# A change to a kernel

A Trainium2 kernel in raw Bass. Each change is traced through the code before it is run; then its result is given, and at the end why.

## The inputs

From the reference program:

~~~python
kernel_name = 'mk_seq_preln_d1_jaxref_r2_7df2fe'
_drawn_inputs = setup_inputs
def setup_inputs(seed: int=0):
    np.random.seed(seed)
    _w = jnp.asarray
    def _L0_attn_setup():
        import jax, jax.numpy as jnp
        import numpy as np
        from jax import lax
        N_EMBD = 512
        N_HEAD = 16
        HEAD_DIM = N_EMBD // N_HEAD
        EPS = 1e-06
        B, T = (4, 1024)
        def _feature_map(x):
            return jax.nn.elu(x) + 1.0
        key = jax.random.key(seed)
        ks = jax.random.split(key, 5)
        scale = 1.0 / np.sqrt(N_EMBD)
        return {'x': jax.random.normal(ks[0], (B, T, N_EMBD), jnp.float32), 'W_attn': jax.random.normal(ks[1], (N_EMBD, 3 * N_EMBD), jnp.float32) * scale, 'b_attn': jax.random.normal(ks[2], (3 * N_EMBD,), jnp.float32) * 0.01, 'W_proj': jax.random.normal(ks[3], (N_EMBD, N_EMBD), jnp.float32) * scale, 'b_proj': jax.random.normal(ks[4], (N_EMBD,), jnp.float32) * 0.01}
    _L0_attn_in = _L0_attn_setup()
    def _L0_ffn_setup():
        import jax, jax.numpy as jnp
        import numpy as np
        FP8_MAX = 448.0
        SCALE = 1.0
        _FP8_DTYPE = getattr(jnp, 'float8_e4m3fn', jnp.float16)
        def quantize_e4m3(t, scale):
            return jnp.clip(t / scale, -FP8_MAX, FP8_MAX).astype(_FP8_DTYPE)
        key = jax.random.key(seed)
        kx, kw = jax.random.split(key)
        B, N, C, F = (8, 2048, 512, 512)
        x = jax.random.normal(kx, (B, N, C), dtype=jnp.float32)
        weight = jax.random.normal(kw, (F, C), dtype=jnp.float32) * 0.02
        bias = jnp.zeros((F,), dtype=jnp.float32)
        return {'x': x, 'weight': weight, 'bias': bias}
    _L0_ffn_in = _L0_ffn_setup()
    _d = {'L0_attn_x': _L0_attn_in['x'], 'L0_attn_W_attn': _L0_attn_in['W_attn'], 'L0_attn_b_attn': _L0_attn_in['b_attn'], 'L0_attn_W_proj': _L0_attn_in['W_proj'], 'L0_attn_b_proj': _L0_attn_in['b_proj'], 'L0_ffn_weight': _L0_ffn_in['weight'], 'L0_ffn_bias': _L0_ffn_in['bias']}
    _x0 = _d['L0_attn_x']
    _d['L0_attn_x'] = jax.random.normal(jax.random.fold_in(jax.random.key(seed), 1), (8, 1024, 512), dtype=_x0.dtype)
    del _x0
    return _d
def setup_inputs(seed=0):
    import zlib
    import numpy as np
    out = dict(_drawn_inputs(seed))
    spreads = {'L0_ffn_bias': (0.0, 0.1)}
    factors = {'L0_attn_b_attn': 4.521, 'L0_attn_b_proj': 4.684}
    for name, (base, spread) in spreads.items():
        noise = np.random.default_rng([zlib.crc32(name.encode()), seed]).standard_normal(out[name].shape)
        drawn = base * np.exp(spread * noise) if base else spread * noise
        out[name] = jnp.asarray(drawn.astype(out[name].dtype))
    for name, factor in factors.items():
        out[name] = (out[name] * factor).astype(out[name].dtype)
    return out
~~~

## The kernel

This version passes the check below. Parts that the changes do not touch are left out, as marked.

~~~python
from contextlib import ExitStack
import concourse.bass as bass
from concourse import mybir
ALU = mybir.AluOpType
ACT = mybir.ActivationFunctionType
AX = mybir.AxisListType
F32 = mybir.dt.float32
F32R = mybir.dt.float32r
F16 = mybir.dt.float16
BF16 = mybir.dt.bfloat16
F8 = mybir.dt.float8e4
I32 = mybir.dt.int32
D = 512
B = 8
T = 1024
P = 128
NT = B * T // P
NB = NT // 4
PER = T // P
LN_EPS = 1e-5
DEN_EPS = 1e-6
NX = 14
NR = 3
ORDER = (0, 4, 1, 5, 2, 6, 3, 7, 8, 9, 10, 11)
ORDER_0 = (0, 1, 2, 3, 4, 5, 6, 7, 8, 9, 10, 11)
FEATURES = (0, 4, 1, 5, 2, 6, 3, 7)
FEATURES_0 = (0, 1, 2, 3, 4, 5, 6, 7)
XB_ORDER = (*(m for n in range(8) for m in (n + 8, n)), *range(16, NT))
def qkv_count(j, i):
    return 12 * j + (ORDER if j else ORDER_0).index(i) + 1
def phi_count(j, i):
    return 8 * j + (FEATURES if j else FEATURES_0).index(i) + 1
def xb_count(m):
    return XB_ORDER.index(m) + 1
def state_count(n):
    return n + 1 - (n + 1) // PER
def tail(n):
    return n >= NT - 4
def dve_heads(n):
    return 3 if tail(n) else 1
def masked_dve(n, h):
    return n + 1 if not tail(n) else NT - 4 + 3 * (n - NT + 4) + h + 1
def masked_act(n, h):
    return 3 * n + h if not tail(n) else 3 * (NT - 4) + n - NT + 5
class Engine:
    def __init__(self, e):
        self.e = e
        self.seen = {}
    def wait_ge(self, sem, value):
        if self.seen.get(sem.name, 0) < value:
            self.e.wait_ge(sem, value)
            self.seen[sem.name] = value
def build(nc, x_d, wa_d, ba_d, wp_d, bp_d, wf_d, bf_d, out_d):
    ctx = ExitStack()
    with ctx:
        def sb(name, shape, dt):
            return ctx.enter_context(nc.sbuf_tensor(name, shape, dt))
        def psum(name):
            return ctx.enter_context(nc.psum_tensor(name, [P, 512], F32))
        def sem(name):
            return ctx.enter_context(nc.semaphore(f"s_{name}"))
        xs = sb("xs", [P, NX, D], F32)
        xn = sb("xn", [P, 2, D], F32)
        xnhl = sb("xnhl", [P, 4, 2, D], F16)
        xt = sb("xt", [P, 8, D], F16)
        qkv = [sb(f"qkv{i}", [P, 12, D], F32) for i in range(2)]
        ktok = sb("ktok", [P, 2, D], F32)
        rel = sb("rel", [P, 2, D], F32)
        sm = sb("sm", [P, 4, D], F32)
        state = sb("state", [P, 2, D], F32)
        cum = sb("cum", [P, 4, D], F32)
        carry = sb("carry", [P, 4], F32)
        rden = [sb(f"rden{i}", [P, 4, D], F32) for i in range(2)]
        y = sb("y", [P, D], F32)
        yh = sb("yh", [P, 2, D], F16)
        yl = sb("yl", [P, 2, D], F16)
# ... lines 77 to 86 left out
        causal = sb("causal", [P, P], BF16)
        pick = sb("pick", [P, 8, 4], F32)
        lend = sb("lend", [P, 4, P], BF16)
        part = sb("part", [P, 2, 16], F32)
        less = sb("less", [P, 4], F32)
        ident = sb("ident", [P, P], F32)
# ... lines 93 to 95 left out
        bf = sb("bf", [P, D], F32)
        half = sb("half", [P, 1], F32)
        st1 = sb("st1", [P, 4, 12], F32)
        st2 = sb("st2", [P, 4, 12], F32)
        wm = sb("wm", [P, 36], F32)
        R = [psum(f"R{i}") for i in range(NR)]
        S = [psum(f"S{i}") for i in range(4)]
        Y = psum("Y")
        xth, xtl = xt[:, 0:4, :], xt[:, 4:8, :]
        UN = [wm[:, 7 * i + 4:7 * i + 5] for i in range(4)]
        UP = [wm[:, 7 * i + 5:7 * i + 6] for i in range(4)]
        UN_V, UN_P = wm[:, 33:34], wm[:, 34:35]
        raw = qkv[1][:, :, :].rearrange("p a n -> p (a n)").rearrange("p (k n) -> p k n", k=4)
        raw_p = xs[:, NX - 4:NX, :]
# ... lines 110 to 117 left out
        s_wf, s_wp, s_bqk, s_bva, s_bias = sem("wf"), sem("wp"), sem("bqk"), sem("bva"), sem("bias")
# ... lines 119 to 121 left out
        s_t1, s_qkv, s_den, s_lent, s_score = sem("t1"), sem("qkv"), sem("den"), sem("lent"), sem("score")
        s_ktr, s_delta, s_av, s_proj = sem("ktr"), sem("delta"), sem("av"), sem("proj")
        s_ffn, s_t2, s_most = sem("ffn"), sem("t2"), sem("most")
        s_xth, s_wh, s_relu, s_whi = sem("xth"), sem("wh"), sem("relu"), sem("whi")
        s_xhi, s_ktok, s_dene = sem("xhi"), sem("ktok"), sem("dene")
        s_top16, s_mid16, s_rden = sem("top16"), sem("mid16"), sem("rden")
        s_scopy, s_wph, s_x28, s_x2b = sem("scopy"), sem("wph"), sem("x28"), sem("x2b")
        s_yh, s_o16 = sem("yh"), sem("o16")
        s_bn1, s_var1, s_bn2, s_var2 = sem("bn1"), sem("var1"), sem("bn2"), sem("var2")
        s_peak, s_all, s_range, s_up = sem("peak"), sem("all"), sem("range"), sem("up")
        s_xtl = sem("xtl")
        s_wl, s_wfd, s_phi, s_vs, s_bv = sem("wl"), sem("wfd"), sem("phi"), sem("vs"), sem("bv")
        s_xlo, s_v, s_scan, s_carry = sem("xlo"), sem("v"), sem("scan"), sem("carry")
        s_wpl, s_dinv, s_rest, s_third, s_less = sem("wpl"), sem("dinv"), sem("rest"), sem("third"), sem("less")
        s_smd, s_state, s_y, s_x1, s_res = sem("smd"), sem("state"), sem("y"), sem("x1"), sem("res")
        s_ident, s_causal, s_pick, s_zeros, s_half = sem("ident"), sem("causal"), sem("pick"), sem("zeros"), sem("half")
        s_rs1, s_xn, s_rs2, s_x2, s_xb, s_x1b = sem("rs1"), sem("xn"), sem("rs2"), sem("x2"), sem("xb"), sem("x1b")
        s_qc = sem("qc")
        s_sel, s_yl, s_lend, s_part = sem("sel"), sem("yl"), sem("lend"), sem("part")
        bank = {}
        def four(t):
            return t.rearrange("p (g m) -> p g m", g=4)
        def over(t):
            return t.unsqueeze(1).broadcast_to([P, 4, P])
        def inverse(j):
            a = rden[j % 2]
            b = a[:, 3, :].bitcast(BF16)
            return a[:, 0, :], b[:, 0:D], b[:, D:2 * D]
        def parts(n):
            j, c = divmod(n, 4)
            return qkv[j % 2], j, c, slice(c * P, (c + 1) * P)
        block = ctx.enter_context(nc.Block())
        @block.tensor
        def _(e):
            pe = Engine(e)
            ring = {"n": 0, "free": [None] * NR}
            def take(key, freed, value):
                r = ring["n"] % NR
                ring["n"] += 1
                if ring["free"][r]:
                    pe.wait_ge(*ring["free"][r])
                ring["free"][r] = (freed, value)
                bank[key] = R[r]
                return R[r]
            def matmul(out, a, b, start, stop):
                return e.matmul(out, a, b, start=start, stop=stop, skip_group_check=True)
            def transposes(out, ins):
                for i, a in enumerate(ins):
                    last = e.transpose(out[:, i * P:(i + 1) * P], a, ident[:, :])
                return last
            def t1(m):
                out = take(("t1", m), s_xtl, m + 1)
                pe.wait_ge(s_ident, 2)
                pe.wait_ge(s_xn, m + 1)
                transposes(out, [xn[:, m % 2, k * P:(k + 1) * P] for k in range(4)]).then_inc(s_t1, 1)
            def most(i):
                out = take(("most", i), s_all, i + 1)
                pe.wait_ge(s_ident, 2)
                pe.wait_ge(s_peak, i + 1)
                matmul(out[:, 0:P], wm[:, 7 * i:7 * i + 1].broadcast_to([P, P]), ident[:, :], True, True).then_inc(s_most, 1)
            def proj_qkv(j, i):
# ... lines 183 to 205 left out
                for m, (a, b) in enumerate(mms):
# ... lines 207 to 210 left out
                    mm = matmul(out[:, :], a, b, m == 0, m == 11)
                mm.then_inc(s_qkv, 1)
            def den(j):
                out = take(("den", j), s_dene, j + 1)
                pe.wait_ge(s_pick, 5)
                pe.wait_ge(s_qc, 4 * j + 4)
                for g in range(4):
                    mm = matmul(out[32 * g:32 * g + 32, :], pick[:, :, :].rearrange("p s h -> p (s h)"), cum[:, g, :],
                                True, True)
                mm.then_inc(s_den, 1)
            def lend_out(j, groups):
                for g in groups:
                    out = take(("lent", 4 * j + g), s_rden, 4 * j + g + 1)
                    pe.wait_ge(s_lend, 4)
                    pe.wait_ge(s_third, j + 1)
                    matmul(out[:, :], lend[:, g, :], inverse(j)[2], True, True).then_inc(s_lent, 1)
            def k_tokens(n):
                src, j, c, cols = parts(n)
                if n % PER == PER - 1:
                    return
                if n >= 2:
                    pe.wait_ge(s_y, n - 1)
                for g in range(4):
                    pe.wait_ge(s_phi, phi_count(j, 4 + g))
                transposes(Y, [src[:, 4 + g, cols] for g in range(4)]).then_inc(s_ktr, 1)
            def scores(n):
                src, j, c, cols = parts(n)
                for g in range(4):
                    pe.wait_ge(s_phi, phi_count(j, g))
                    pe.wait_ge(s_phi, phi_count(j, 4 + g))
                    for h in range(4):
                        rows = slice(32 * h, 32 * h + 32)
                        if n and g == 0:
                            if h < dve_heads(n - 1):
                                pe.wait_ge(s_smd, masked_dve(n - 1, h))
                            else:
                                pe.wait_ge(s_scopy, masked_act(n - 1, h))
                        mm = e.matmul(S[h][:, g * P:(g + 1) * P], src[rows, 4 + g, cols], src[rows, g, cols],
                                      start=True, stop=True)
                        if g == 3:
                            mm.then_inc(s_score, 1)
            def update(n):
                src, j, c, cols = parts(n)
                if n % PER == PER - 1:
                    return
                out = take(("delta", n), s_state, state_count(n))
                pe.wait_ge(s_ktok, state_count(n))
                pe.wait_ge(s_v, n + 1)
                for g in range(4):
                    for h in range(4):
                        at = (4 * g + h) * 32
                        mm = matmul(out[32 * h:32 * h + 32, 32 * g:32 * g + 32], ktok[:, n % 2, at:at + 32],
                                    src[:, 8 + c, at:at + 32], True, True)
                mm.then_inc(s_delta, 1)
            def values(n):
                src, j, c, cols = parts(n)
                first = n % PER == 0
                if n:
                    pe.wait_ge(s_y, n)
                if n + 1 < NT and (n + 1) % PER != PER - 1:
                    pe.wait_ge(s_ktok, state_count(n + 1))
                if not first:
                    pe.wait_ge(s_state, state_count(n - 1))
                    for g in range(4):
                        matmul(Y[:, g * P:(g + 1) * P], state[:, n % 2, g * P:(g + 1) * P], src[:, g, cols],
                               g == 0, False)
                pe.wait_ge(s_v, n + 1)
                for g in range(4):
                    for h in range(4):
                        if h < dve_heads(n):
                            pe.wait_ge(s_smd, masked_dve(n, h))
                        else:
                            pe.wait_ge(s_sel, masked_act(n, h))
                        col = (4 * g + h) * 32
                        mm = matmul(Y[32 * h:32 * h + 32, g * P:(g + 1) * P], src[:, 8 + c, col:col + 32],
                                    sm[:, h, g * P:(g + 1) * P], first and g == 0, True)
                mm.then_inc(s_av, 1)
            def proj(n):
                out = take(("proj", n), s_x1, n + 1)
                pe.wait_ge(s_wpl, 1)
                pe.wait_ge(s_yh, n + 1)
                for i, (b, g) in enumerate([(b, g) for b in (wph, wpl) for g in range(4)]):
                    matmul(out[:, :], yh[:, n % 2, g * P:(g + 1) * P], b[:, g, :], i == 0, False)
                pe.wait_ge(s_yl, n + 1)
                for g in range(4):
                    mm = matmul(out[:, :], yl[:, n % 2, g * P:(g + 1) * P], wph[:, g, :], False, g == 3)
                mm.then_inc(s_proj, 1)
            def t2(n):
                if n >= NT - 2:
                    out = take(("t2", n), s_x28, n + 1)
                    pe.wait_ge(s_x2, n + 1)
                    transposes(out, [x2[:, n % 2, k * P:(k + 1) * P] for k in range(4)]).then_inc(s_t2, 1)
            def ffn(n):
# ... lines 304 to 309 left out
                for k in range(4):
                    mm = matmul(out[:, :], x2t[:, n % 2, k, :], wft[:, k, :], k == 0, k == 3)
                mm.then_inc(s_ffn, 1)
            def ahead(j, s):
                if j < NB:
                    proj_qkv(j, ORDER[s])
                    if s == 10:
                        den(j)
# ... lines 318 to 355 left out
        def _(e):
            act = Engine(e)
            def copy(out, in_, **more):
                return e.activation(out, in_, ACT.Copy, **more)
# ... lines 360 to 374 left out
            def attn_weight(i):
                cols = slice(i * 256, (i + 1) * 256)
                act.wait_ge(s_up, i // 2 + 1)
                copy(wh[:, :, cols], raw[:, :, cols], scale=UP[i // 2]).then_inc(s_wh, 1)
            def proj_weight():
                act.wait_ge(s_up, 4)
                copy(wph[:, :, :], raw_p, scale=UP[3]).then_inc(s_wph, 1)
            def ffn_half():
                act.wait_ge(s_wfd, 1)
                copy(w_hi, w_f, scale=0.5, saturate=False).then_inc(s_whi, 1)
            def ln1_parts(m):
                act.wait_ge(s_xn, m + 1)
                if m >= 8:
                    act.wait_ge(s_xt[m % 4], 16 * (m // 4 - 1))
                copy(xnhl[:, m % 4, 0, :], xn[:, m % 2, :]).then_inc(s_xhi, 1)
            def den(j):
                act.wait_ge(s_den, j + 1)
                if j >= 2:
                    act.wait_ge(s_y, 4 * j - 4)
                elif j:
                    act.wait_ge(s_wft, 64)
                copy(inverse(j)[0], bank["den", j][:, :], bias=DEN_EPS).then_inc(s_dene, 1)
            def den_top(j):
                act.wait_ge(s_dinv, j + 1)
                copy(inverse(j)[1], inverse(j)[0]).then_inc(s_top16, 1)
            def den_middle(j):
                act.wait_ge(s_rest, j + 1)
                copy(inverse(j)[1], inverse(j)[0]).then_inc(s_mid16, 1)
            def lend_out(j, groups):
                for g in groups:
                    act.wait_ge(s_lent, 4 * j + g + 1)
                    copy(rden[j % 2][:, g, :], bank["lent", 4 * j + g][:, :]).then_inc(s_rden, 1)
            def k_tokens(n):
                if n % PER == PER - 1:
                    return
                act.wait_ge(s_ktr, state_count(n))
                if n >= 2 and (n - 2) % PER != PER - 1:
                    act.wait_ge(s_delta, state_count(n - 2))
                copy(ktok[:, n % 2, :], Y[:, :]).then_inc(s_ktok, 1)
            def scores(n):
                for h in range(dve_heads(n), 4):
                    act.wait_ge(s_score, 4 * n + h + 1)
                    if n:
                        act.wait_ge(s_av, n)
                    else:
                        act.wait_ge(s_qkv, 12)
                    copy(sm[:, h, :], S[h][:, :]).then_inc(s_scopy, 1)
            def t2(n):
                i = n % 2
                if n >= NT - 2:
                    act.wait_ge(s_t2, n - NT + 3)
                    act.wait_ge(s_x2b, n)
                    copy(x28[:, :], bank["t2", n][:, :], saturate=False).then_inc(s_x28, 1)
                    act.wait_ge(s_x28, n + 1)
                    act.wait_ge(s_ffn, n - 1)
                    copy(x2t[:, i, :, :], four(x28[:, :])).then_inc(s_x2b, 1)
                    return
                act.wait_ge(s_x2, n + 1)
                if n:
                    act.wait_ge(s_x2b, n)
                copy(x28[:, :], x2[:, i, :], saturate=False).then_inc(s_x28, 1)
                act.wait_ge(s_x28, n + 1)
                if n >= 2:
                    act.wait_ge(s_x2t[i], 16 * (n // 2))
                copy(x2b[:, i, :], x28[:, :]).then_inc(s_x2b, 1)
            def values(n):
                act.wait_ge(s_y, n + 1)
                if n >= 2:
                    act.wait_ge(s_proj, n - 1)
                copy(yh[:, n % 2, :], y[:, :]).then_inc(s_yh, 1)
            def ffn(n):
                act.wait_ge(s_ffn, n + 1)
                if n >= 2:
                    act.wait_ge(s_res, n - 1)
                copy(o16[:, n % 2, :], bank["ffn", n][:, :]).then_inc(s_o16, 1)
            def ahead(j, s):
                if j < NB:
                    if s < 8:
                        phi(j, ORDER[s])
                    if s == 10:
                        den(j)
            for m in range(4):
                act.wait_ge(s_t1, m + 1)
                copy(xt0[:, 0:4, m * P:(m + 1) * P], four(bank["t1", m][:, :])).then_inc(s_xth, 1)
            attn_weight(0)
            attn_weight(1)
# ... lines 461 to 477 left out
            den(0)
            den_top(0)
            den_middle(0)
            for n in range(NT + 2):
                j, c = divmod(n, 4)
                if n < NT:
                    ahead(j + 1, 3 * c)
                    scores(n)
                    if n + 8 < NT:
                        ln1_parts(n + 8)
                    if n == 0:
                        proj_weight()
                    ahead(j + 1, 3 * c + 1)
                    if c == 0:
# ... lines 492 to 510 left out
        def _(e):
            dve = Engine(e)
            def stats(src, row, s_bn, s_var, n):
                e.bn_stats(row[:, 0:6], src).then_inc(s_bn, 1)
                dve.wait_ge(s_bn, 2 * n + 1)
                e.bn_aggr(row[:, 6:8], row[:, 0:6]).then_inc(s_bn, 1)
                dve.wait_ge(s_bn, 2 * n + 2)
                e.tensor_scalar(row[:, 8:9], row[:, 6:7], -1.0, None, ALU.mult)
                e.tensor_scalar(row[:, 9:10], row[:, 7:8], LN_EPS, None, ALU.add).then_inc(s_var, 1)
            def ln1(m):
                dve.wait_ge(s_x[m % NX], 16 * (m // NX + 1))
                if m >= 4:
                    dve.wait_ge(s_xn, m - 3)
                stats(xs[:, m % NX, :], st1[:, m % 4, :], s_bn1, s_var1, m)
            def ln1_parts(m):
                dve.wait_ge(s_xhi, m - 3)
                if m >= 8:
                    dve.wait_ge(s_xt[m % 4], 16 * (m // 4 - 1))
                e.tensor_tensor(xnhl[:, m % 4, 1, :], xn[:, m % 2, :], xnhl[:, m % 4, 0, :],
                                ALU.subtract).then_inc(s_xlo, 1)
            def phi(j, i):
                u = phi_count(j, i)
                dve.wait_ge(s_relu, u)
                e.scalar_tensor_tensor(qkv[j % 2][:, i, :], qkv[j % 2][:, i, :], 1.0, rel[:, (u - 1) % 2, :],
                                       ALU.min, ALU.add).then_inc(s_phi, 1)
            def v_out(j, t):
                dve.wait_ge(s_qkv, qkv_count(j, 8 + t))
                dve.wait_ge(s_bv, 1)
                if j >= 2:
                    dve.wait_ge(s_av, 4 * j - 4)
                e.scalar_tensor_tensor(qkv[j % 2][:, 8 + t, :], bank["qkv", j, 8 + t][:, :], UN_V, bv[:, :],
                                       ALU.mult, ALU.add).then_inc(s_v, 1)
            def denominators(j, g):
# ... lines 544 to 549 left out
                if j % 2:
                    dve.wait_ge(s_carry, 4 * (j // 2) + g + 1)
                    e.tensor_tensor_scan(c, k, k, carry[:, g:g + 1], ALU.add, ALU.bypass).then_inc(s_scan, 1)
                else:
                    e.tensor_tensor_scan(c, k, k, 0.0, ALU.add, ALU.bypass).then_inc(s_scan, 1)
                    dve.wait_ge(s_scan, u + 1)
                    e.tensor_copy(carry[:, g:g + 1], c[:, D - 1:D]).then_inc(s_carry, 1)
            def invert(j):
                dve.wait_ge(s_dene, j + 1)
                inv = inverse(j)[0]
                e.reciprocal(inv, inv).then_inc(s_dinv, 1)
            def den_rest(j):
                inv, top, _ = inverse(j)
                dve.wait_ge(s_less, 2)
                dve.wait_ge(s_top16, j + 1)
                e.scalar_tensor_tensor(inv, top, less[:, 2:3], inv, ALU.mult, ALU.add).then_inc(s_rest, 1)
            def den_third(j):
                rest, mid, three = inverse(j)
                dve.wait_ge(s_mid16, j + 1)
                e.scalar_tensor_tensor(three, mid, less[:, 3:4], rest, ALU.mult, ALU.add).then_inc(s_third, 1)
            def scores(n):
                for h in range(dve_heads(n)):
                    dve.wait_ge(s_score, 4 * n + h + 1)
                    dve.wait_ge(s_causal, 2)
                    if n:
                        dve.wait_ge(s_av, n)
                    else:
                        dve.wait_ge(s_qkv, 12)
                    e.tensor_tensor(four(sm[:, h, :]), four(S[h][:, :]), over(causal[:, :]),
                                    ALU.mult).then_inc(s_smd, 1)
            def update(n):
                if n % PER == PER - 1:
                    return
                dve.wait_ge(s_delta, state_count(n))
                dve.wait_ge(s_zeros, 1)
                if n:
                    dve.wait_ge(s_av, n)
                if n % PER:
                    dve.wait_ge(s_state, state_count(n - 1))
                for h in range(4):
                    rows = slice(32 * h, 32 * h + 32)
                    fresh = four(bank["delta", n][rows, 0:P])
                    new = four(state[rows, (n + 1) % 2, :])[:, :, rows]
                    old = four(state[rows, n % 2, :])[:, :, rows]
                    if n % PER == 0:
                        a = e.tensor_copy(new, fresh)
                    else:
                        a = e.tensor_tensor(new, fresh, old, ALU.add)
                a.then_inc(s_state, 1)
            def values(n):
                j, c = divmod(n, 4)
                dve.wait_ge(s_av, n + 1)
                dve.wait_ge(s_rden, 4 * j + 4)
                if n:
                    dve.wait_ge(s_yl, n)
                    dve.wait_ge(s_yh, n)
                e.tensor_tensor(four(y[:, :]), four(Y[:, :]), rden[j % 2][:, :, c * P:(c + 1) * P],
                                ALU.mult).then_inc(s_y, 1)
            def proj(n):
                x = xs[:, n % NX, :]
                dve.wait_ge(s_proj, n + 1)
                dve.wait_ge(s_xb, xb_count(n))
                e.scalar_tensor_tensor(x, bank["proj", n][:, :], UN_P, x, ALU.mult, ALU.add).then_inc(s_x1, 1)
                dve.wait_ge(s_x1, n + 1)
                if n >= 4:
                    dve.wait_ge(s_x2, n - 3)
                stats(x, st2[:, n % 4, :], s_bn2, s_var2, n)
            def ffn(n):
                x = xs[:, n % NX, :]
                dve.wait_ge(s_o16, n + 1)
                dve.wait_ge(s_x1b, n + 1)
                e.tensor_tensor(x, o16[:, n % 2, :], x, ALU.add).then_inc(s_res, 1)
            def ahead(j, s):
                if j < NB:
                    if s < 8:
                        phi(j, ORDER[s])
                    else:
                        v_out(j, s - 8)
                    if s in (2, 4, 6, 8):
                        denominators(j, (s - 2) // 2)
            def peak(src, dst, axes):
                return e.tensor_reduce(dst, src, axes, ALU.max, apply_absolute_value=True)
            def pow2(dst, src):
                return e.tensor_scalar(dst.bitcast(I32), src.bitcast(I32), 0x7F800000, None, ALU.bitwise_and)
            def scale(i):
                at = 7 * i
                dve.wait_ge(s_most, i + 1)
                e.tensor_reduce(wm[:, at + 1:at + 2], bank["most", i][:, 0:P], AX.X, ALU.max).then_inc(s_all, 1)
                dve.wait_ge(s_all, i + 1)
                e.tensor_scalar(wm[:, at + 2:at + 3], wm[:, at + 1:at + 2], 2.0 ** -80, 2.0 ** 80,
                                ALU.max, ALU.min).then_inc(s_range, 1)
                dve.wait_ge(s_range, 3 * i + 1)
                pow2(wm[:, at + 3:at + 4], wm[:, at + 2:at + 3]).then_inc(s_range, 1)
                dve.wait_ge(s_range, 3 * i + 2)
                e.tensor_scalar(wm[:, at + 4:at + 5], wm[:, at + 3:at + 4], 2.0 ** -13, None,
                                ALU.mult).then_inc(s_range, 1)
                dve.wait_ge(s_range, 3 * i + 3)
                e.reciprocal(wm[:, at + 5:at + 6], wm[:, at + 4:at + 5]).then_inc(s_up, 1)
            def attn_peak(i):
                dve.wait_ge(s_wa[i], 16)
                peak(raw[:, :, i * D:(i + 1) * D], wm[:, 7 * i:7 * i + 1], AX.XY).then_inc(s_peak, 1)
            def t1_parts(m):
                cols = slice(m * P, (m + 1) * P)
                dve.wait_ge(s_xth, m + 1)
                e.tensor_tensor(xt0[:, 4:8, cols], four(bank["t1", m][:, :]), xt0[:, 0:4, cols],
                                ALU.subtract).then_inc(s_xtl, 1)
            def attn_weight(i):
                cols = slice(i * 256, (i + 1) * 256)
                dve.wait_ge(s_wh, i + 1)
                e.scalar_tensor_tensor(wl[:, :, cols], raw[:, :, cols], UP[i // 2], wh[:, :, cols],
                                       ALU.mult, ALU.subtract).then_inc(s_wl, 1)
            def v_scale():
# ... lines 662 to 665 left out
                e.scalar_tensor_tensor(wm[:, 29:30], wm[:, 17:18], 2.0 * D, wm[:, 28:29],
                                       ALU.mult, ALU.add).then_inc(s_vs, 1)
                dve.wait_ge(s_vs, 2)
                pow2(wm[:, 30:31], wm[:, 29:30]).then_inc(s_vs, 1)
                dve.wait_ge(s_vs, 3)
                e.tensor_scalar(wm[:, 31:32], wm[:, 30:31], 2.0 ** -14, None, ALU.mult).then_inc(s_vs, 1)
                dve.wait_ge(s_vs, 4)
                e.reciprocal(wm[:, 32:33], wm[:, 31:32]).then_inc(s_vs, 1)
                dve.wait_ge(s_vs, 5)
                e.tensor_tensor(UN_V, UN[2], wm[:, 32:33], ALU.mult)
                e.tensor_scalar(bv[:, :], bv[:, :], wm[:, 32:33], None, ALU.mult).then_inc(s_bv, 1)
            def proj_peak():
                dve.wait_ge(s_wp, 16)
                peak(raw_p, wm[:, 21:22], AX.XY).then_inc(s_peak, 1)
            def proj_scale():
                scale(3)
                dve.wait_ge(s_up, 4)
                e.tensor_tensor(UN_P, UN[3], wm[:, 31:32], ALU.mult)
            def proj_weight():
                dve.wait_ge(s_wph, 1)
                e.scalar_tensor_tensor(wpl[:, :, :], raw_p, UP[3], wph[:, :, :],
                                       ALU.mult, ALU.subtract).then_inc(s_wpl, 1)
            def ffn_low():
                dve.wait_ge(s_wf, 16)
                e.tensor_scalar(w_f, w_f, 448.0, -448.0, ALU.min, ALU.max).then_inc(s_wfd, 1)
                dve.wait_ge(s_wfd, 1)
                e.tensor_scalar(w_lo, w_f, 240.0, -240.0, ALU.min, ALU.max, saturate=False).then_inc(s_wfd, 1)
            def ffn_high():
                dve.wait_ge(s_whi, 1)
                dve.wait_ge(s_wfd, 2)
                e.scalar_tensor_tensor(w_hi, w_hi, 2.0, w_lo, ALU.mult, ALU.subtract, saturate=False).then_inc(s_wfd, 1)
                dve.wait_ge(s_wfd, 3)
                e.tensor_scalar(w_hi, w_hi, 1.5 * 2.0 ** 23, -1.5 * 2.0 ** 23, ALU.add, ALU.add,
                                saturate=False).then_inc(s_wfd, 1)
                dve.wait_ge(s_wfd, 4)
                e.tensor_tensor(w_b, w_hi, w_lo, ALU.add).then_inc(s_wfd, 1)
            def parts_less():
                dve.wait_ge(s_part, 3)
                e.tensor_reduce(less[:, 0:2], part[:, :, :], AX.X, ALU.add).then_inc(s_less, 1)
                dve.wait_ge(s_less, 1)
                e.tensor_scalar(less[:, 2:3], less[:, 0:1], -1.0, None, ALU.add)
                e.scalar_tensor_tensor(less[:, 3:4], less[:, 0:1], -1.0, less[:, 1:2], ALU.add, ALU.add).then_inc(s_less, 1)
            for m in range(4):
                ln1(m)
# ... lines 710 to 750 left out
            den_third(0)
            for n in range(NT + 2):
                j, c = divmod(n, 4)
                if n < NT:
                    if n + 8 < NT:
                        ln1(n + 8)
                    ahead(j + 1, 3 * c)
                    scores(n)
                    if j + 1 == NB:
                        proj(n - 1)
                    if n + 8 < NT:
                        ln1_parts(n + 8)
                    if n == 0:
                        ffn_low()
# ... lines 765 to 786 left out
        def _(e):
            pool = Engine(e)
            def norm(dst, src, row, s_rs, s_done, n):
                e.tensor_tensor(row[:, 10:11], row[:, 9:10], half[:, :], ALU.pow).then_inc(s_rs, 1)
                pool.wait_ge(s_rs, n + 1)
                return e.tensor_scalar(dst, src, row[:, 8:9], row[:, 10:11], ALU.add, ALU.mult).then_inc(s_done, 1)
            def ln1(m):
                pool.wait_ge(s_var1, m + 1)
                pool.wait_ge(s_half, 1)
                if 2 <= m < 6:
                    pool.wait_ge(s_t1, m - 1)
                elif m >= 6:
                    pool.wait_ge(s_xlo, m - 5)
                norm(xn[:, m % 2, :], xs[:, m % NX, :], st1[:, m % 4, :], s_rs1, s_xn, m)
            def add_bp(m):
                x = xs[:, m % NX, :]
                pool.wait_ge(s_xn, m + 1)
                pool.wait_ge(s_bias, 32)
                e.tensor_tensor(x, x, bp[:, :], ALU.add).then_inc(s_xb, 1)
            def denominators(j, g):
                u = 4 * j + g
                c = cum[:, g, :]
                if j % 2:
                    pool.wait_ge(s_scan, u + 1)
                else:
                    pool.wait_ge(s_carry, 4 * (j // 2) + g + 1)
                pool.wait_ge(s_phi, phi_count(j, g))
                e.tensor_tensor(c, c, qkv[j % 2][:, g, :], ALU.mult).then_inc(s_qc, 1)
            def scores(n):
                for h in range(dve_heads(n), 4):
                    pool.wait_ge(s_scopy, masked_act(n, h))
                    e.affine_select(out=four(sm[:, h, :]), in_=four(sm[:, h, :]), compare_op=ALU.is_ge, fill=0.0,
                                    base=0, pattern=[[0, 4], [1, P]], channel_multiplier=-1).then_inc(s_sel, 1)
            def values(n):
                pool.wait_ge(s_yh, n + 1)
                if n >= 2:
                    pool.wait_ge(s_proj, n - 1)
                e.tensor_tensor(yl[:, n % 2, :], y[:, :], yh[:, n % 2, :], ALU.subtract).then_inc(s_yl, 1)
            def proj(n):
                x = xs[:, n % NX, :]
                pool.wait_ge(s_var2, n + 1)
                if n >= 2:
                    pool.wait_ge(s_x28, n - 1)
                norm(x2[:, n % 2, :], x, st2[:, n % 4, :], s_rs2, s_x2, n)
                pool.wait_ge(s_x2, n + 1)
                e.tensor_tensor(x, x, bf[:, :], ALU.add).then_inc(s_x1b, 1)
            def after(j, s):
                if j < NB and s in (2, 4, 6, 8):
                    denominators(j, (s - 2) // 2)
            e.memset(ident[:, :], 0.0).then_inc(s_ident, 1)
            pool.wait_ge(s_ident, 1)
            e.affine_select(out=ident[:, :], in_=ident[:, :], compare_op=ALU.not_equal, fill=1.0, base=0,
                            pattern=[[-1, P]], channel_multiplier=1).then_inc(s_ident, 1)
            e.memset(half[:, :], -0.5).then_inc(s_half, 1)
            for m in range(4):
                ln1(m)
            e.memset(causal[:, :], 1.0).then_inc(s_causal, 1)
            pool.wait_ge(s_causal, 1)
            e.affine_select(out=causal[:, :], in_=causal[:, :], compare_op=ALU.is_ge, fill=0.0, base=0,
                            pattern=[[1, P]], channel_multiplier=-1).then_inc(s_causal, 1)
            e.memset(pick[:, :, :], 0.0).then_inc(s_pick, 1)
            for h in range(4):
                pool.wait_ge(s_pick, h + 1)
                e.memset(pick[32 * h:32 * h + 32, :, h:h + 1], 1.0).then_inc(s_pick, 1)
            pool.wait_ge(s_pick, 5)
            e.memset(state[:, :, :], 0.0).then_inc(s_zeros, 1)
            e.memset(part[:, :, :], 0.0).then_inc(s_part, 1)
            for i in range(2):
                pool.wait_ge(s_part, i + 1)
                p = part[:, i, :].rearrange("p (g h) -> p g h", g=4)
                e.affine_select(out=p, in_=p, compare_op=ALU.not_equal, fill=1.0, base=-4 * i,
                                pattern=[[-32, 4], [-1, 4]], channel_multiplier=1).then_inc(s_part, 1)
            e.memset(lend[:, :, :], 0.0).then_inc(s_lend, 1)
            for i in range(3):
                pool.wait_ge(s_lend, i + 1)
                w = lend[:, :, :].rearrange("p g (h n) -> p g h n", h=4)
                e.affine_select(out=w, in_=w, compare_op=ALU.not_equal, fill=1.0, base=-4 * i,
                                pattern=[[-32, 4], [-1, 4], [0, 32]], channel_multiplier=1).then_inc(s_lend, 1)
            for m in range(4, 8):
                ln1(m)
            for g in range(4):
                denominators(0, g)
            for n in range(NT + 1):
                j, c = divmod(n, 4)
                if n < NT:
                    if n + 8 < NT:
                        ln1(n + 8)
                        add_bp(n + 8)
                    after(j + 1, 3 * c)
                    scores(n)
                    if j + 1 == NB:
                        proj(n - 1)
                    if n < 8:
                        add_bp(n)
                    after(j + 1, 3 * c + 1)
                if n == NT:
# ... lines 883 to 889 left out
        def _(e):
            sp = Engine(e)
            def load_x(m):
                if m >= NX:
                    sp.wait_ge(s_out[m % NX], 16 * (m // NX))
                elif m >= NX - 4:
                    sp.wait_ge(s_wpl, 1)
                e.dma_start(xs[:, m % NX, :], x_d[m * P:(m + 1) * P, :]).then_inc(s_x[m % NX], 16)
            def t1(m):
                j, t = divmod(m, 4)
                sp.wait_ge(s_xlo, m - 3)
                if j >= 2:
                    sp.wait_ge(s_qkv, qkv_count(j - 1, 8 + t))
                e.dma_start(xt[:, :, t * P:(t + 1) * P], xnhl[:, t, :, :].rearrange("p a n -> p (a n)"),
                            transpose=True).then_inc(s_xt[t], 16)
            def t2(n):
                if n < NT - 2:
                    sp.wait_ge(s_x2b, n + 1)
                    if n >= 2:
                        sp.wait_ge(s_ffn, n - 1)
                    e.dma_start(x2t[:, n % 2, :, :], x2b[:, n % 2, :], transpose=True).then_inc(s_x2t[n % 2], 16)
            def attn_weight(i):
                cols = slice(i * D, (i + 1) * D)
                e.dma_start(raw[:, :, cols], wa_d[:, cols].rearrange("(k p) n -> p k n", p=P)).then_inc(s_wa[i], 16)
            for m in range(4):
                load_x(m)
            attn_weight(0)
            attn_weight(1)
            e.dma_start(bqk[:, :], ba_d[0:2 * D].rearrange("(i p) -> p i", p=P),
                        allow_slow_non_contiguous=True).then_inc(s_bqk, 16)
            load_x(4)
            load_x(5)
            attn_weight(2)
            e.dma_start(bv[:, :], ba_d[2 * D:3 * D].partition_broadcast(P)).then_inc(s_bva, 16)
            load_x(6)
            load_x(7)
            e.dma_start(raw_p, wp_d.rearrange("(k p) n -> p k n", p=P)).then_inc(s_wp, 16)
            load_x(8)
            load_x(9)
            e.dma_start(bp[:, :], bp_d.partition_broadcast(P)).then_inc(s_bias, 16)
            e.dma_start(bf[:, :], bf_d.partition_broadcast(P)).then_inc(s_bias, 16)
            e.dma_start(w_f, wf_d.rearrange("(k p) n -> p k n", p=P)).then_inc(s_wf, 16)
            for t in range(4):
                t1(4 + t)
            for n in range(NT + 2):
# ... lines 935 to 946 left out
                if n == 0:
                    sp.wait_ge(s_wfd, 5)
                    for f in range(4):
                        e.dma_start(wft[:, :, f * P:(f + 1) * P], w_b[:, f, :], transpose=True).then_inc(s_wft, 16)
                if n >= 2:
                    m = n - 2
# ... lines 953 to 956 left out
_INS = ["L0_attn_x", "L0_attn_W_attn", "L0_attn_b_attn", "L0_attn_W_proj", "L0_attn_b_proj", "L0_ffn_weight",
        "L0_ffn_bias"]
def kernel(**inputs):
# ... lines 960 to 964 left out
    for name in _INS:
# ... lines 966 to 969 left out
        args.append(nc.dram_tensor(f"in_{name}", a.shape, mybir.dt.from_np(a.dtype), kind="ExternalInput").ap())
    args.append(nc.dram_tensor("out_0", (B * T, D), F32, kind="ExternalOutput").ap())
# ... lines 972 to 975 left out
~~~

## The check

Each version is built for the chip and then run in the instruction-level simulator with its race detector on. The run must end, and the outputs must be finite and agree with the reference within bounds. A version can fail by a data race, a semaphore race, a deadlock, NaN or inf, wrong values, a read of memory that it has not written, or a refusal by the build. The simulator fills memory that was never written with NaN and refuses most reads of bytes that still belong to an earlier tile. The race detector takes semaphore waits and drains, with what follows from them, as order. Queue order serves between TensorE's matmuls and transposes, except in the row-tile case below; on another engine it does not order a compute instruction's write after an earlier compute instruction's read, whatever the distance. It also counts as data races, when nothing orders them, two engines on one PSUM bank and 32-partition quadrant, reads included; two matmuls from different row tiles of one tiling mode into one bank and quadrant; and two Pool instructions in which different Q7 cores both read or both write the same 16 partitions, the cores being counted from each operand's start partition. A wait on an engine's compute instruction covers its earlier compute instructions. Most reads of SBUF or PSUM bytes last written under another tensor's name are refused, padding included.

## Change 1, to the kernel above

~~~diff
--- before.py
+++ after.py
@@ -20,7 +20,7 @@
 LN_EPS = 1e-5
 DEN_EPS = 1e-6
 NX = 14
-NR = 3
+NR = 4
 ORDER = (0, 4, 1, 5, 2, 6, 3, 7, 8, 9, 10, 11)
 ORDER_0 = (0, 1, 2, 3, 4, 5, 6, 7, 8, 9, 10, 11)
 FEATURES = (0, 4, 1, 5, 2, 6, 3, 7)
@@ -67,7 +67,7 @@
         ktok = sb("ktok", [P, 2, D], F32)
         rel = sb("rel", [P, 2, D], F32)
         sm = sb("sm", [P, 4, D], F32)
-        state = sb("state", [P, 2, D], F32)
+        state = sb("state", [P, 2, P], F32)
         cum = sb("cum", [P, 4, D], F32)
         carry = sb("carry", [P, 4], F32)
         rden = [sb(f"rden{i}", [P, 4, D], F32) for i in range(2)]
@@ -99,8 +99,8 @@
         st2 = sb("st2", [P, 4, 12], F32)
         wm = sb("wm", [P, 36], F32)
         R = [psum(f"R{i}") for i in range(NR)]
-        S = [psum(f"S{i}") for i in range(4)]
-        Y = psum("Y")
+        S = ctx.enter_context(nc.psum_tensor("S", [P, 4, D], F32))
+        Y = S[:, :, 0:P]
         xth, xtl = xt[:, 0:4, :], xt[:, 4:8, :]
         UN = [wm[:, 7 * i + 4:7 * i + 5] for i in range(4)]
         UP = [wm[:, 7 * i + 5:7 * i + 6] for i in range(4)]
@@ -134,7 +134,7 @@
         s_xlo, s_v, s_scan, s_carry = sem("xlo"), sem("v"), sem("scan"), sem("carry")
         s_wpl, s_dinv, s_rest, s_third, s_less = sem("wpl"), sem("dinv"), sem("rest"), sem("third"), sem("less")
         s_smd, s_state, s_y, s_x1, s_res = sem("smd"), sem("state"), sem("y"), sem("x1"), sem("res")
-        s_ident, s_causal, s_pick, s_zeros, s_half = sem("ident"), sem("causal"), sem("pick"), sem("zeros"), sem("half")
+        s_ident, s_causal, s_pick, s_half = sem("ident"), sem("causal"), sem("pick"), sem("half")
         s_rs1, s_xn, s_rs2, s_x2, s_xb, s_x1b = sem("rs1"), sem("xn"), sem("rs2"), sem("x2"), sem("xb"), sem("x1b")
         s_qc = sem("qc")
         s_sel, s_yl, s_lend, s_part = sem("sel"), sem("yl"), sem("lend"), sem("part")
@@ -218,34 +218,30 @@
                     mm = matmul(out[32 * g:32 * g + 32, :], pick[:, :, :].rearrange("p s h -> p (s h)"), cum[:, g, :],
                                 True, True)
                 mm.then_inc(s_den, 1)
-            def lend_out(j, groups):
-                for g in groups:
-                    out = take(("lent", 4 * j + g), s_rden, 4 * j + g + 1)
+            def lend_out(j, heads):
+                for h in heads:
+                    out = take(("lent", 4 * j + h), s_rden, 4 * j + h + 1)
                     pe.wait_ge(s_lend, 4)
                     pe.wait_ge(s_third, j + 1)
-                    matmul(out[:, :], lend[:, g, :], inverse(j)[2], True, True).then_inc(s_lent, 1)
+                    matmul(out[:, :], lend[:, h, :], inverse(j)[2], True, True).then_inc(s_lent, 1)
             def k_tokens(n):
                 src, j, c, cols = parts(n)
                 if n % PER == PER - 1:
                     return
-                if n >= 2:
-                    pe.wait_ge(s_y, n - 1)
+                out = take(("ktok", n), s_ktok, state_count(n))
                 for g in range(4):
                     pe.wait_ge(s_phi, phi_count(j, 4 + g))
-                transposes(Y, [src[:, 4 + g, cols] for g in range(4)]).then_inc(s_ktr, 1)
+                transposes(out, [src[:, 4 + g, cols] for g in range(4)]).then_inc(s_ktr, 1)
             def scores(n):
                 src, j, c, cols = parts(n)
+                if n:
+                    pe.wait_ge(s_y, n)
                 for g in range(4):
                     pe.wait_ge(s_phi, phi_count(j, g))
                     pe.wait_ge(s_phi, phi_count(j, 4 + g))
                     for h in range(4):
                         rows = slice(32 * h, 32 * h + 32)
-                        if n and g == 0:
-                            if h < dve_heads(n - 1):
-                                pe.wait_ge(s_smd, masked_dve(n - 1, h))
-                            else:
-                                pe.wait_ge(s_scopy, masked_act(n - 1, h))
-                        mm = e.matmul(S[h][:, g * P:(g + 1) * P], src[rows, 4 + g, cols], src[rows, g, cols],
+                        mm = e.matmul(S[:, h, g * P:(g + 1) * P], src[rows, 4 + g, cols], src[rows, g, cols],
                                       start=True, stop=True)
                         if g == 3:
                             mm.then_inc(s_score, 1)
@@ -265,25 +261,26 @@
             def values(n):
                 src, j, c, cols = parts(n)
                 first = n % PER == 0
-                if n:
-                    pe.wait_ge(s_y, n)
-                if n + 1 < NT and (n + 1) % PER != PER - 1:
-                    pe.wait_ge(s_ktok, state_count(n + 1))
+                for h in range(4):
+                    if h < dve_heads(n):
+                        pe.wait_ge(s_smd, masked_dve(n, h))
+                    else:
+                        pe.wait_ge(s_scopy, masked_act(n, h))
                 if not first:
                     pe.wait_ge(s_state, state_count(n - 1))
                     for g in range(4):
-                        matmul(Y[:, g * P:(g + 1) * P], state[:, n % 2, g * P:(g + 1) * P], src[:, g, cols],
-                               g == 0, False)
+                        for h in range(4):
+                            rows = slice(32 * h, 32 * h + 32)
+                            matmul(Y[32 * g:32 * g + 32, h, :], state[rows, n % 2, 32 * g:32 * g + 32],
+                                   src[rows, g, cols], True, False)
                 pe.wait_ge(s_v, n + 1)
-                for g in range(4):
-                    for h in range(4):
-                        if h < dve_heads(n):
-                            pe.wait_ge(s_smd, masked_dve(n, h))
-                        else:
-                            pe.wait_ge(s_sel, masked_act(n, h))
+                for h in range(4):
+                    if h >= dve_heads(n):
+                        pe.wait_ge(s_sel, masked_act(n, h))
+                    for g in range(4):
                         col = (4 * g + h) * 32
-                        mm = matmul(Y[32 * h:32 * h + 32, g * P:(g + 1) * P], src[:, 8 + c, col:col + 32],
-                                    sm[:, h, g * P:(g + 1) * P], first and g == 0, True)
+                        mm = matmul(Y[32 * g:32 * g + 32, h, :], src[:, 8 + c, col:col + 32],
+                                    sm[:, h, g * P:(g + 1) * P], first, True)
                 mm.then_inc(s_av, 1)
             def proj(n):
                 out = take(("proj", n), s_x1, n + 1)
@@ -400,17 +397,17 @@
             def den_middle(j):
                 act.wait_ge(s_rest, j + 1)
                 copy(inverse(j)[1], inverse(j)[0]).then_inc(s_mid16, 1)
-            def lend_out(j, groups):
-                for g in groups:
-                    act.wait_ge(s_lent, 4 * j + g + 1)
-                    copy(rden[j % 2][:, g, :], bank["lent", 4 * j + g][:, :]).then_inc(s_rden, 1)
+            def lend_out(j, heads):
+                for h in heads:
+                    act.wait_ge(s_lent, 4 * j + h + 1)
+                    copy(rden[j % 2][:, h, :], bank["lent", 4 * j + h][:, :]).then_inc(s_rden, 1)
             def k_tokens(n):
                 if n % PER == PER - 1:
                     return
                 act.wait_ge(s_ktr, state_count(n))
                 if n >= 2 and (n - 2) % PER != PER - 1:
                     act.wait_ge(s_delta, state_count(n - 2))
-                copy(ktok[:, n % 2, :], Y[:, :]).then_inc(s_ktok, 1)
+                copy(ktok[:, n % 2, :], bank["ktok", n][:, :]).then_inc(s_ktok, 1)
             def scores(n):
                 for h in range(dve_heads(n), 4):
                     act.wait_ge(s_score, 4 * n + h + 1)
@@ -418,7 +415,7 @@
                         act.wait_ge(s_av, n)
                     else:
                         act.wait_ge(s_qkv, 12)
-                    copy(sm[:, h, :], S[h][:, :]).then_inc(s_scopy, 1)
+                    copy(sm[:, h, :], S[:, h, :]).then_inc(s_scopy, 1)
             def t2(n):
                 i = n % 2
                 if n >= NT - 2:
@@ -481,8 +478,8 @@
             for n in range(NT + 2):
                 j, c = divmod(n, 4)
                 if n < NT:
+                    scores(n)
                     ahead(j + 1, 3 * c)
-                    scores(n)
                     if n + 8 < NT:
                         ln1_parts(n + 8)
                     if n == 0:
@@ -575,27 +572,21 @@
                         dve.wait_ge(s_av, n)
                     else:
                         dve.wait_ge(s_qkv, 12)
-                    e.tensor_tensor(four(sm[:, h, :]), four(S[h][:, :]), over(causal[:, :]),
+                    e.tensor_tensor(four(sm[:, h, :]), four(S[:, h, :]), over(causal[:, :]),
                                     ALU.mult).then_inc(s_smd, 1)
             def update(n):
                 if n % PER == PER - 1:
                     return
                 dve.wait_ge(s_delta, state_count(n))
-                dve.wait_ge(s_zeros, 1)
                 if n:
                     dve.wait_ge(s_av, n)
                 if n % PER:
                     dve.wait_ge(s_state, state_count(n - 1))
-                for h in range(4):
-                    rows = slice(32 * h, 32 * h + 32)
-                    fresh = four(bank["delta", n][rows, 0:P])
-                    new = four(state[rows, (n + 1) % 2, :])[:, :, rows]
-                    old = four(state[rows, n % 2, :])[:, :, rows]
-                    if n % PER == 0:
-                        a = e.tensor_copy(new, fresh)
-                    else:
-                        a = e.tensor_tensor(new, fresh, old, ALU.add)
-                a.then_inc(s_state, 1)
+                new, old, fresh = state[:, (n + 1) % 2, :], state[:, n % 2, :], bank["delta", n][:, 0:P]
+                if n % PER == 0:
+                    e.tensor_copy(new, fresh).then_inc(s_state, 1)
+                else:
+                    e.tensor_tensor(new, fresh, old, ALU.add).then_inc(s_state, 1)
             def values(n):
                 j, c = divmod(n, 4)
                 dve.wait_ge(s_av, n + 1)
@@ -603,7 +594,7 @@
                 if n:
                     dve.wait_ge(s_yl, n)
                     dve.wait_ge(s_yh, n)
-                e.tensor_tensor(four(y[:, :]), four(Y[:, :]), rden[j % 2][:, :, c * P:(c + 1) * P],
+                e.tensor_tensor(four(y[:, :]), Y, rden[j % 2][:, :, c * P:(c + 1) * P],
                                 ALU.mult).then_inc(s_y, 1)
             def proj(n):
                 x = xs[:, n % NX, :]
@@ -675,7 +666,7 @@
                 e.tensor_tensor(UN_V, UN[2], wm[:, 32:33], ALU.mult)
                 e.tensor_scalar(bv[:, :], bv[:, :], wm[:, 32:33], None, ALU.mult).then_inc(s_bv, 1)
             def proj_peak():
-                dve.wait_ge(s_wp, 16)
+                dve.wait_ge(s_wp, 64)
                 peak(raw_p, wm[:, 21:22], AX.XY).then_inc(s_peak, 1)
             def proj_scale():
                 scale(3)
@@ -754,8 +745,8 @@
                 if n < NT:
                     if n + 8 < NT:
                         ln1(n + 8)
+                    scores(n)
                     ahead(j + 1, 3 * c)
-                    scores(n)
                     if j + 1 == NB:
                         proj(n - 1)
                     if n + 8 < NT:
@@ -849,7 +840,6 @@
                 pool.wait_ge(s_pick, h + 1)
                 e.memset(pick[32 * h:32 * h + 32, :, h:h + 1], 1.0).then_inc(s_pick, 1)
             pool.wait_ge(s_pick, 5)
-            e.memset(state[:, :, :], 0.0).then_inc(s_zeros, 1)
             e.memset(part[:, :, :], 0.0).then_inc(s_part, 1)
             for i in range(2):
                 pool.wait_ge(s_part, i + 1)
@@ -859,9 +849,9 @@
             e.memset(lend[:, :, :], 0.0).then_inc(s_lend, 1)
             for i in range(3):
                 pool.wait_ge(s_lend, i + 1)
-                w = lend[:, :, :].rearrange("p g (h n) -> p g h n", h=4)
+                w = lend[:, :, :].rearrange("p h (g n) -> p h g n", g=4)
                 e.affine_select(out=w, in_=w, compare_op=ALU.not_equal, fill=1.0, base=-4 * i,
-                                pattern=[[-32, 4], [-1, 4], [0, 32]], channel_multiplier=1).then_inc(s_lend, 1)
+                                pattern=[[-1, 4], [-32, 4], [0, 32]], channel_multiplier=1).then_inc(s_lend, 1)
             for m in range(4, 8):
                 ln1(m)
             for g in range(4):
@@ -872,8 +862,8 @@
                     if n + 8 < NT:
                         ln1(n + 8)
                         add_bp(n + 8)
+                    scores(n)
                     after(j + 1, 3 * c)
-                    scores(n)
                     if j + 1 == NB:
                         proj(n - 1)
                     if n < 8:
@@ -923,7 +913,9 @@
             e.dma_start(bv[:, :], ba_d[2 * D:3 * D].partition_broadcast(P)).then_inc(s_bva, 16)
             load_x(6)
             load_x(7)
-            e.dma_start(raw_p, wp_d.rearrange("(k p) n -> p k n", p=P)).then_inc(s_wp, 16)
+            wp_h = wp_d.rearrange("(g h i) n -> h g i n", g=4, h=4)
+            for h in range(4):
+                e.dma_start(raw_p[:, h, :], wp_h[h]).then_inc(s_wp, 16)
             load_x(8)
             load_x(9)
             e.dma_start(bp[:, :], bp_d.partition_broadcast(P)).then_inc(s_bias, 16)
~~~

### Trace

1. Hunks in order.
- `NR` 3 to 4: a fourth ring bank.
- `state` shrinks to `[P, 2, P]`.
- `S` becomes one `[P, 4, D]` PSUM tensor; `Y = S[:, :, 0:P]` aliases it.
- `s_zeros` removed.
- PE `lend_out`: index renamed. PE `k_tokens`: writes a ring bank freed by `s_ktok`, drops the `s_y` wait. PE `scores`: waits `s_y >= n` in place of `s_smd`/`s_scopy`.
- PE `values`: new waits, 16 state matmuls of K=32, output at `Y[32g:32g+32, h, :]`, new start flags.
- ACT `k_tokens`, `scores`: new sources; `lend_out`: index renamed; `scores` moves before `ahead`.
- DVE `scores`, `update`, `values`: new operands, `update` is one instruction; `proj_peak` waits 64; `scores` moves before `ahead`.
- Pool: `state` memset removed, `lend` pattern swapped, `scores` moves before `after`.
- SP: `raw_p` loaded by four DMAs on `s_wp`.

2. PSUM space. Each `R` is 512 × 4 B = 2 KiB, four banks. `S` is 4 × 2 KiB. The total is 8 banks, as before (3 + 4 + 1). `S[:, h, :]` is exactly one bank, so every matmul output stays inside a bank. SBUF only shrinks.

3. Can `Y` overwrite scores still being read? PE `values(n)` first waits on all four heads. For n = 0: `s_smd >= 1`, then `s_scopy >= 1, 2, 3`, matching one DVE and three ACT increments. For n = 30: 31 and 91, 92, 93. For n = 63: `masked_dve` gives 60 + 9 + h + 1 = 70, 71, 72, and `masked_act(63, 3)` gives 180 + 63 − 64 + 5 = 184 = 3·60 + 4. All four banks are evacuated before the first `Y` write.

4. Can new scores overwrite `Y`, or collide with its reader? DVE `values(n-1)` reads the four banks after `s_av >= n` and increments `s_y` to n. PE `scores(n)` opens with `pe.wait_ge(s_y, n)`. That increment follows `values(n-1)` on PE, which followed the waits of step 3, so the dropped `s_smd`/`s_scopy` waits are implied. While DVE reads `Y`, ACT's next read of `S` sits behind `s_score >= 4n + h + 1`, hence behind `s_y`. The Trainium skill, "Advanced Engine Details and Errata", states that trn2 can read several PSUM banks in one instruction, and the DVE multiply has one PSUM input.

5. Accumulation flags. The Trainium skill, "PSUM — Partial Sum Buffer", states that a first matmul clears the bits of its bank on the quadrants it writes. State matmul (g, h) writes bank h, quadrant g, with start true; the 16 pairs are distinct, so none clears another. The value matmul (h, g) then adds with start false. For n = 0, 8, …, 56 no state matmul runs and `first` is true on all 16 value matmuls, again one per bank and quadrant. Stale scores in columns 0:128 are overwritten in both cases.

6. Row tiles. The state matmul reads `state[rows, ...]` and `src[rows, g, cols]`, both starting at partition 32h, and writes bank h. Bank h therefore receives K=32 writes from row tile h alone, in `scores` and in `values`. The value matmul is K=128, M=32 into the same bank and quadrant, with no semaphore after the 32×32 state matmul. The check counts row tiles of one tiling mode; these two differ in mode, and the PSUM page states that matmuls start and complete in program order. Scores to state matmuls are separated by the waits of step 3.

7. `state` contents. PE `update` writes `out[32h + d, 32g + e]` for head 4g + h over all 128 × 128 elements, and DVE now takes the block whole. The lhsT `state[rows, n % 2, 32g:32g+32]` contracts over d with q rows 32h of chunk g, giving v feature e at partition 32g + e of bank h. The value matmul uses `col = (4g + h) * 32` and `sm[:, h, gP:(g+1)P]`, the same head. Without the memset: `update(0)` copies into slot 1, read by `values(1)` after `s_state >= 1`; `update(1)` writes slot 0 from slot 1, read by `values(2)`. `values(8)` reads no state, and `update(8)` copies into slot 1 after `s_av >= 8`. Every byte is written before its first read.

8. `rden` layout. `den` places head 4g + h, part i, at partition 32g + 4i + h. The new select fills 1.0 where p − 4i − h − 32g = 0 in view `[p, h, g, n]`. For h = 1, g = 2, i = 0, p = 65 feeds output partitions 64 to 95 of `rden[:, 1, :]`, which is head 9, as in `Y[64:96, 1]`. The layouts agree.

9. Projection weight. `y` chunk h, partition 32g + i holds feature 128g + 32h + i, and `wp_h[h][g, i]` is row 128g + 32h + i. The source is `[4, 32, 512]` and the destination `[128, 512]`: 65,536 elements each, same order, contiguous 2 KiB rows, partitions on dim 0. Whether unequal dim splits are accepted the Trainium skill does not say outright. The four DMAs write disjoint slots. The printed wait is `s_wp >= 64`, met only when all four have landed, and ACT `proj_weight` follows through `s_up >= 4`.

10. The `ktok` ring slot. `state_count` gives 1 at n = 0, 7 at n = 6, 8 at n = 8 and 56 at n = 62; both engines skip n % 8 = 7. The slot is released by the ACT copy that reads it, and that copy waits `s_ktr >= state_count(n)`. The dropped `s_ktok` wait in `values` protected only the old `Y`; `update` keeps its own `s_ktok` wait.

11. Removed memset. `pool.wait_ge(s_pick, 5)` stays, so the `part` memset starts after the `pick` writes complete. DVE `update` touches nothing else that Pool initialises.

12. Can the new orders cycle? PE `scores(n)` now needs PE `values(n-1)` issued earlier. The PE main loop, `proj_qkv` and the ACT `phi` are left out, so this is not decided by printed lines. The moved `scores(n)` calls wait on `s_score`, `s_av >= n` (for n = 0 `s_qkv >= 12`), `s_scopy` and, on DVE, `s_causal >= 2`. None of these needs `ahead(j + 1, 3c)`, since the scores of block j use only `phi_count(j, ·)`. The delayed release of that projection bank has a ring one slot longer.

13. Weighing. No printed line gives a certain fault. Open risks, in order: a deadlock if the unprinted PE loop issues `scores(n)` before `values(n-1)`; a refusal of the DMA shapes; a race report between the two tiling modes. The riskiest new access is the `Y` write into the score banks, closed by the `s_smd`/`s_scopy` waits at the head of `values` and by `pe.wait_ge(s_y, n)` in `scores`. The version is expected to pass.

Verdict before the run: it passes the check (chance of passing: 62 in 100).

### Result

The version passed the check. It also gave the right result on a Trainium2 chip.

## Why change 1 passed

A near version failed with a data race:

~~~text
RaceCondition: Serialization hazard (Pool instruction with Q7 core 0 writing SBUF partitions 96-111 then Pool instruction with Q7 core 6 writing SBUF partitions 96-111): the earlier instruction is Pool instruction #23 and engine Pool is only synchronized with Pool instructions through #22 when the current instruction issues; two Q7 cores both reading, or both writing, the same 16 SBUF partitions at the same time can corrupt data and hang the Pool engine (seen on trn2 hardware). Make the Pool engine wait for the earlier instruction's completion before it issues the current one.
Earlier instruction:
[cut]
~~~

From that version to this one:

~~~diff
--- before.py
+++ after.py
@@ -840,4 +840,5 @@
                 pool.wait_ge(s_pick, h + 1)
                 e.memset(pick[32 * h:32 * h + 32, :, h:h + 1], 1.0).then_inc(s_pick, 1)
+            pool.wait_ge(s_pick, 5)
             e.memset(part[:, :, :], 0.0).then_inc(s_part, 1)
             for i in range(2):
~~~

The weak place was the deleted Pool line `e.memset(state[:, :, :], 0.0).then_inc(s_zeros, 1)`. The wait in front of it stays, so `pool.wait_ge(s_pick, 5)` now separates the last `pick` memset (h = 3, `pick[96:128, :, 3:4]`) from `e.memset(part[:, :, :], 0.0)`. One full memset plus four slices make 5 increments, so 5 means all have completed.

The near version lacks that wait. Its message names Q7 core 0 and then core 6, both writing partitions 96-111. The check counts cores from an operand's start partition: the slice starting at 96 gives 96-111 to core 0, and a memset starting at 0 gives them to core 6 (6 × 16 = 96). The pair is therefore likely the h = 3 `pick` memset and the `part` memset. The rule, from the message and the check: two cores writing the same 16 partitions need a wait or an explicit drain between the two instructions, even for different tensors.

The Trainium skill, "GPSIMD Engine Reference", agrees that consecutive Pool instructions are no barrier between cores. The near version on a chip is not run.

The trace in hindsight. Step 11 decided it: it saw that `pool.wait_ge(s_pick, 5)` survives the removed memset and orders the `part` memset after the `pick` writes, though it did not name the Q7-core hazard that the wait prevents. Steps 3 to 6 closed the aliasing of `Y` onto the score banks. No step's numbers are false. Step 12 rested on the left-out PE loop, `proj_qkv` and ACT `phi`; step 9 left the DMA shapes open; step 6 rested on the K=128 and K=32 matmuls differing in tiling mode. The pass settles all three: no deadlock, `wp_h[h]` into `raw_p[:, h, :]` builds, no race report. The chip run also gave the right result.

To carry over. When a Pool instruction is deleted, keep the wait that stood before it if an earlier Pool instruction, neighbour or not, writes a slice starting at another partition than one that a later Pool instruction writes, their partitions overlap and nothing else orders the two.
